# A change to a kernel

A Trainium2 kernel in raw Bass. Each change is traced through the code before it is run; then its result is given, and at the end why.

## The inputs

The reference program's inputs, by name, type and shape:

~~~text
L0_attn_x: float32 [4, 512, 128]
L0_attn_Wq: float32 [128, 128]
L0_attn_Wk: float32 [128, 128]
L0_attn_Wv: float32 [128, 128]
L0_attn_Wo: float32 [128, 128]
L0_ffn_Wqkv: float32 [6, 128, 3072]
L0_ffn_q_scale: float32 [6, 64]
L0_ffn_k_scale: float32 [6, 64]
L0_ffn_Wo: float32 [6, 1024, 128]
L0_ffn_ln_g: float32 [6, 128]
L0_ffn_ln_b: float32 [6, 128]
L0_ffn_W1: float32 [6, 128, 682]
L0_ffn_b1: float32 [6, 682]
L0_ffn_W2: float32 [6, 341, 128]
L0_ffn_b2: float32 [6, 128]
~~~

## The kernel

This version passes the check below. Parts that the changes do not touch are left out, as marked.

~~~python
import numpy as np
import concourse.bass as bass
from concourse import mybir
from contextlib import ExitStack
F32 = mybir.dt.float32
F16 = mybir.dt.float16
BF16 = mybir.dt.bfloat16
ALU = mybir.AluOpType
ACT = mybir.ActivationFunctionType
AX = mybir.AxisListType
P = 128
DIM = 128
BATCHES, SEQ = 4, 512
TOKENS = BATCHES * SEQ
DEPTH = 6
HEADS, DH, WIN = 16, 64, 32
INNER = HEADS * DH
PAIRS = HEADS // 2
TILES = SEQ // P
WPT = P // WIN
KEYS = 2 * WIN
CH = 512
HPC = CH // DH
W_SCALE = 64.0
# ... lines 25 to 29 left out
GH, GD = 16, 8
HPG = 4
GROUPS = GH // HPG
# ... lines 33 to 42 left out
def build(nc, x_in, gWq, gWk, gWv, gWo, Wqkv, q_scale, k_scale, Wo, ln_g, ln_b, W1, b1, W2, b2,
          rope_in, ident_in, mask_in, slot_in, sel_in, out):
    ctx = ExitStack()
    with ctx:
        def sb(name, shape, dt=F32):
            return ctx.enter_context(nc.sbuf_tensor(name, shape, dt))
# ... lines 49 to 56 left out
        slot = sb("slot", [P, 2])
        sel = sb("sel", [P, 2, GROUPS, P])
        resid = sb("resid", [P, BATCHES, SEQ])
        xs = sb("xs", [P, BATCHES, SEQ])
        w_stage = sb("w_stage", [P, 3 * INNER])
        w_hi = sb("w_hi", [P, 3 * INNER], F16)
        w_lo = sb("w_lo", [P, 3 * INNER], F16)
# ... lines 64 to 70 left out
        in_hi = sb("in_hi", [P, WIN + SEQ], F16)
        in_lo = sb("in_lo", [P, WIN + SEQ], F16)
# ... lines 73 to 77 left out
        t1 = sb("t1", [P, 2, CH])
        t2 = sb("t2", [P, 2, CH])
        rot = sb("rot", [P, 2, CH])
        qkn = sb("qkn", [P, 1, 4, CH])
        qT = sb("qT", [P, 2, PAIRS, P])
        kT = sb("kT", [P, 2, PAIRS, WIN + P])
        vw = sb("vw", [P, TILES, WPT, CH])
# ... lines 85 to 90 left out
        oT = sb("oT", [P, PAIRS, SEQ])
        f_in = sb("f_in", [P, SEQ])
        xc = sb("xc", [P, SEQ])
        sqd = sb("sqd", [P, SEQ])
# ... lines 95 to 99 left out
        gel = sb("gel", [P, 2, SEQ])
        hid = sb("hid", [P, 3, SEQ])
        ps = [ctx.enter_context(nc.psum_tensor(f"ps{i}", [P, 512], F32)) for i in range(8)]
        proj, tr, sc, ov = ps[0:2], ps[2:4], ps[4:6], ps[6:8]
        def sem(name):
            return ctx.enter_context(nc.semaphore(name))
# ... lines 106 to 171 left out
        def wait_apart(eng, semaphore, value):
            eng.wait_ge(semaphore, value)
# ... lines 174 to 176 left out
        xtok = vw[:, :, :, :].rearrange("p a w c -> p (a w c)")[:, 0:n_x * DIM].rearrange("p (t d) -> p t d", d=DIM)
        gw_in = rope_tmp = w_stage[:, 0:4 * P].rearrange("p (k c) -> p k c", k=4)
# ... lines 179 to 181 left out
        with nc.Block() as block:
            @block.sync
            def _(sp):
# ... lines 185 to 193 left out
                sp.dma_start(slot[:, :], slot_in).then_inc(loaded, 16)
# ... lines 195 to 209 left out
            def _(pe):
                pe.wait_ge(loaded, 160)
                for g in range(4):
                    if g >= 2:
                        pe.wait_ge(init_act, g - 1)
                    for i in range(4):
                        last = pe.transpose(tr[g % 2][:, i * P:(i + 1) * P], xtok[:, 4 * g + i, :], ident[:, :])
                    last.then_inc(init_pe, 1)
                pe.wait_ge(init_act, 3)
                for i in range(4):
                    last = pe.transpose(tr[0][:, i * P:(i + 1) * P], gw_in[:, i, :], ident[:, :])
                last.then_inc(init_pe, 1)
            @block.scalar
            def _(act):
                for g in range(4):
                    act.wait_ge(init_pe, g + 1)
                    act.activation(resid[:, g, :], tr[g % 2][:, :], ACT.Copy).then_inc(init_act, 1)
                act.wait_ge(init_pe, 5)
                act.activation(gwT[:, :, :], tr[0][:, :].rearrange("p (k c) -> p k c", k=4), ACT.Copy)
                act.activation(veps[:, 0:1], ident[:, 0:1], ACT.Copy).then_inc(init_act, 1)
# ... lines 230 to 232 left out
        def norm_block(add_half, normed):
            base = Norm.n
            Norm.n += BATCHES
            with nc.Block() as block:
                @block.vector
                def _(dve):
                    for b in range(BATCHES):
                        k = 5 * (base + b)
                        if add_half:
                            dve.scalar_tensor_tensor(resid[:, b, :], xs[:, b, :], 0.5, resid[:, b, :],
                                                     ALU.mult, ALU.add).then_inc(ln_dve, 1)
                        else:
                            dve.engine_nop().then_inc(ln_dve, 1)
                        if not normed:
                            for _i in range(4):
                                dve.engine_nop().then_inc(ln_dve, 1)
                            continue
# ... lines 250 to 253 left out
                        dve.tensor_scalar(veps[:, :], proj[1][:, 0:TILES], LN_EPS, None, ALU.add).then_inc(ln_dve, 1)
                        dve.wait_ge(ln_pool, base + b + 1)
                        dve.tensor_tensor(diag[:, :, :], ident[:, :].unsqueeze(1).broadcast_to([P, TILES, P]),
                                          rstd[:, :].unsqueeze(2).broadcast_to([P, TILES, P]),
                                          ALU.mult).then_inc(ln_dve, 1)
                        dve.wait_ge(ln_pe, 3 * (base + b) + 3)
                        dve.tensor_tensor(xs[:, b, :], xc[:, :], proj[0][:, :], ALU.mult).then_inc(ln_dve, 1)
# ... lines 261 to 274 left out
                def _(pe):
                    for b in range(BATCHES):
# ... lines 277 to 280 left out
                        for i in range(TILES):
                            last = pe.matmul(proj[1][:, i:i + 1], sqd[:, i * P:(i + 1) * P], mean_w[:, 0:1],
                                             start=True, stop=True)
                        last.then_inc(ln_pe, 1)
# ... lines 285 to 287 left out
        def stack(half):
            L0 = half * DEPTH
            def dma_block(sp):
                with sp.Fori(0, DEPTH) as l:
                    L = l + L0
                    sp.wait_ge(dve_wlo, layer_done(L - 1, 5, 6))
                    sp.dma_start(w_stage[:, :], Wqkv[bass.ds(l, 1), :, :].rearrange("a p n -> p (a n)")).then_inc(w_loaded, 16)
# ... lines 295 to 314 left out
            def pe_program(pe):
# ... lines 316 to 318 left out
                def tqk(T, p, cs, n):
                    for c in cs:
                        tr_fill(n + c)
                        pe.wait_ge(dve_qkn, tile_done(T, c, 4))
                        for i in range(4):
                            last = pe.transpose(tr[c % 2][:, i * P:(i + 1) * P], qkn[:, 0, c, i * P:(i + 1) * P], ident[:, :])
                        last.then_inc(pe_tqk, 1)
# ... lines 326 to 329 left out
                def a_qk(T, s, c, free):
                    for sm, v in free:
                        pe.wait_ge(sm, v)
                    cols = slice(WIN + s * P, WIN + (s + 1) * P)
                    three_pass(proj[c % 2][:, :], cols, lambda w: w[:, c * CH:(c + 1) * CH]).then_inc(pe_qk, 1)
                def values(T, s, windows, free=()):
                    for sm, v in free:
                        pe.wait_ge(sm, v)
                    for j in windows:
# ... lines 339 to 342 left out
                        cols = slice(WIN * (WPT * s + j), WIN * (WPT * s + j) + KEYS)
                        for par in range(2):
                            last = three_pass(proj[j % 2][par * KEYS:(par + 1) * KEYS, :], cols,
                                              lambda w: w[:, 2 * INNER:].rearrange("p (n a d) -> p n a d", a=2, d=DH)[:, :, par, :])
                        last.then_inc(pe_v, 1)
                def scores(T, s, par, n, free):
# ... lines 349 to 355 left out
                    pe.matmul(sc[par][:, :], identb[:, :],
                              maskb[:, 1 if s == 0 else 0, :].unsqueeze(1).broadcast_to([P, HPC, KEYS]),
                              start=True, stop=False, skip_group_check=True)
                    r = slice(par * DH, (par + 1) * DH)
                    for pair in range(PAIRS):
                        for w in range(WPT):
                            last = pe.matmul(sc[par][w * WIN:(w + 1) * WIN, pair * KEYS:(pair + 1) * KEYS],
                                             qT[r, p, pair, w * WIN:(w + 1) * WIN],
                                             kT[r, p, pair, w * WIN:w * WIN + KEYS],
                                             start=False, stop=True, skip_group_check=True)
                    last.then_inc(pe_s, 1)
                def tprob(T, p, n):
                    pe.wait_ge(act_exp, tile_done(T))
                    for g in range(2):
                        tr_fill(n + g)
                        for i in range(4):
                            last = pe.transpose(tr[g][:, i * P:(i + 1) * P],
                                                prob[:, p, 4 * g + i, :, :].rearrange("q a k -> q (a k)"), ident[:, :])
                        last.then_inc(pe_tp, 1)
                def outputs(T, v, par, n):
# ... lines 376 to 378 left out
                    r = slice(par * KEYS, (par + 1) * KEYS)
                    for pair in range(PAIRS):
                        for w in range(WPT):
                            last = pe.matmul(ov[par][w * WIN:(w + 1) * WIN, pair * DH:(pair + 1) * DH],
                                             pT[r, pair, w * WIN:(w + 1) * WIN], vw[r, v, w, pair * DH:(pair + 1) * DH],
                                             start=True, stop=True, skip_group_check=True)
                    last.then_inc(pe_pv, 1)
                def tout(T, n):
                    pe.wait_ge(dve_on, tile_done(T, 1, 2))
                    for g in range(2):
                        tr_fill(n + g)
                        for i in range(4):
                            last = pe.transpose(tr[g][:, i * P:(i + 1) * P],
                                                on[:, 4 * g + i, :, :].rearrange("q a d -> q (a d)"), ident[:, :])
                        last.then_inc(pe_to, 1)
                def f_wo(B, free, n):
# ... lines 395 to 399 left out
                    for c in range(PAIRS):
                        last = pe.matmul(proj[1][:, :], wo_sb[:, c, :], oT[:, c, :], start=c == 0, stop=c == PAIRS - 1)
                    last.then_inc(pe_wo, 1)
# ... lines 403 to 406 left out
                def f_var(B, T):
                    pe.wait_ge(dve_sub, tile_done(T, 1, 2))
                    pe.wait_ge(act_sqd, batch_done(B))
                    for i in range(TILES):
                        last = pe.matmul(sc[1][:, i:i + 1], sqd[:, i * P:(i + 1) * P], mean_w[:, 0:1], start=True, stop=True)
                    last.then_inc(pe_var, 1)
# ... lines 413 to 417 left out
                def f_hid(B, f, free=(), parts=(0, 1)):
                    o, n = FCH[f]
                    pe.wait_ge(act_xg, batch_done(B))
                    for k in parts:
# ... lines 422 to 424 left out
                        elif free:
                            pe.wait_ge(*free[k])
                        pe.matmul(proj[k][0:n, :], w1_sb[:, bank + o:bank + o + n], xg[:, :], start=True, stop=True).then_inc(done, 1)
                def f_w2(B, T):
                    pe.wait_ge(dve_sub, tile_done(T, 0, 2))
                    pe.wait_ge(dve_hid, batch_done(B, 2, 3))
                    for f, (o, n) in enumerate(FCH):
                        last = pe.matmul(sc[0][:, :], w2_sb[0:n, f, :], hid[0:n, f, :], start=f == 0, stop=f == 2)
                    last.then_inc(pe_w2, 1)
                def step(L, new_layer, B, T, s, n, has_a, has1, has2, has3, ff, tail):
# ... lines 435 to 504 left out
                    elif ff and s == 2:
# ... lines 506 to 561 left out
            def act_program(act):
                def squares(T, c):
                    act.wait_ge(pe_qk, tile_done(T, c, 4))
                    act.wait_ge(dve_rot, tile_done(T - 1, c, 4))
                    act.activation(raw[:, c, :], proj[c % 2][:, :], ACT.Copy)
                    act.activation(sq[:, c, :], proj[c % 2][:, :], ACT.Square).then_inc(act_sq, 1)
                def store_qk(T, s, cs):
                    p = s % 2
                    act.wait_ge(pe_s, tile_done(T - 2, 1, 2))
                    for c in cs:
# ... lines 572 to 577 left out
                        act.activation(dst, src, ACT.Copy).then_inc(act_tr, 1)
# ... lines 579 to 582 left out
                def store_v(T, p, windows):
                    act.wait_ge(pe_pv, tile_done(T - TILES, 1, 2))
                    for j in windows:
                        act.wait_ge(pe_v, tile_done(T, j, 4))
                        act.activation(vw[:, p, j, :], proj[j % 2][:, :], ACT.Copy, scale=1.0 / W_SCALE).then_inc(act_v, 1)
                def store_out(T, B, s):
                    act.wait_ge(pe_wo, batch_done(B - 1))
                    for g in range(2):
                        act.wait_ge(pe_to, tile_done(T, g, 2))
                        act.activation(oT[:, 4 * g:4 * g + 4, s * P:(s + 1) * P],
                                       tr[g][:, :].rearrange("p (n t) -> p n t", n=4), ACT.Copy).then_inc(act_tr, 1)
                def store_prob(T):
                    act.wait_ge(pe_pv, tile_done(T - 1, 1, 2))
                    for g in range(2):
                        act.wait_ge(pe_tp, tile_done(T, g, 2))
                        act.activation(pT[:, 4 * g:4 * g + 4, :],
                                       tr[g][:, :].rearrange("p (n t) -> p n t", n=4), ACT.Copy).then_inc(act_tr, 1)
                def f_input(B, xb):
# ... lines 601 to 603 left out
                    act.activation(f_in[0:h, :], xs[0:h, xb, :], ACT.Copy).then_inc(act_fin, 1)
                    act.activation(f_in[h:DIM, 1:SEQ], xs[h:DIM, xb, 0:SEQ - 1], ACT.Copy).then_inc(act_fin, 1)
# ... lines 606 to 610 left out
                def f_affine(B):
                    act.wait_ge(dve_xn, batch_done(B))
                    act.wait_ge(pe_var, batch_done(B))
                    act.activation(xg[:, :], xn[:, :], ACT.Identity, bias=vec[:, 1:2], scale=vec[:, 0:1]).then_inc(act_xg, 1)
# ... lines 615 to 620 left out
                def split_in(B, xb):
# ... lines 622 to 624 left out
                    act.activation(in_hi[0:h, WIN:], xs[0:h, xb, :], ACT.Copy).then_inc(act_in, 1)
                    act.activation(in_hi[h:DIM, WIN + 1:], xs[h:DIM, xb, 0:SEQ - 1], ACT.Copy).then_inc(act_in, 1)
                def step(T, s, has_a, has1, has2, has3, ff, tail, B, xb, Lf):
# ... lines 628 to 655 left out
                    elif ff and s == 2:
# ... lines 657 to 668 left out
                def body(L, B, xb, new_layer, started, prev_xb=None, Lf=None):
                    if new_layer:
                        act.wait_ge(w_loaded, (L + 2) * 16)
                        act.wait_ge(pe_v, tile_done(B * TILES - 1, 3, 4))
                        for c in range(6):
                            act.activation(w_hi[:, c * CH:(c + 1) * CH], w_stage[:, c * CH:(c + 1) * CH], ACT.Copy,
                                           scale=W_SCALE).then_inc(act_whi, 1)
# ... lines 676 to 697 left out
            def dve_program(dve):
                def bc(ap, n):
                    return ap.unsqueeze(2).broadcast_to([P, HPC, n])
                def rotary(T, s, c):
# ... lines 702 to 706 left out
                    dve.tensor_reduce(n2[:, c, :], sq[:, c, :].rearrange("p (h d) -> p h d", d=DH),
                                      axis=AX.X, op=ALU.add).then_inc(dve_n2, 1)
                    dve.wait_ge(pool_add, tile_done(T, c - 2, 4))
                    src = raw[:, c, :].rearrange("p (h d) -> p h d", d=DH)
                    a1 = t1[:, b, :].rearrange("p (h d) -> p h d", d=DH)
# ... lines 712 to 714 left out
                    dve.tensor_tensor(a1, src, cos, ALU.mult)
                    dve.tensor_tensor(a2[:, :, 0:hd], src[:, :, hd:DH], sin[:, :, 0:hd], ALU.mult)
                    dve.tensor_tensor(a2[:, :, hd:DH], src[:, :, 0:hd], sin[:, :, hd:DH], ALU.mult).then_inc(dve_rot, 1)
                def normalise(T, s, c):
                    dve.wait_ge(pool_add, tile_done(T, c, 4))
                    dve.wait_ge(pool_r, tile_done(T, 2 * c + 1, 8))
                    dve.wait_ge(pe_tqk, tile_done(T - 1, c, 4))
                    dve.tensor_tensor(qkn[:, 0, c, :].rearrange("p (h d) -> p h d", d=DH),
                                      rot[:, c % 2, :].rearrange("p (h d) -> p h d", d=DH), bc(rn[:, c, :], DH),
                                      ALU.mult).then_inc(dve_qkn, 1)
# ... lines 725 to 734 left out
                def sums(T, p):
                    dve.wait_ge(act_exp, tile_done(T))
                    dve.wait_ge(dve_rs, tile_done(T - 2))
                    dve.tensor_reduce(psumr[:, p, :], prob[:, p, :, :, :].rearrange("q n a k -> q (n a) k"),
                                      axis=AX.X, op=ALU.add).then_inc(dve_sum, 1)
# ... lines 740 to 742 left out
                def out_norm(T, p):
                    dve.wait_ge(dve_rs, tile_done(T))
                    dve.wait_ge(pe_to, tile_done(T - 1, 1, 2))
                    for par in range(2):
                        dve.wait_ge(pe_pv, tile_done(T, par, 2))
                        dve.tensor_tensor(on[:, :, par, :], ov[par][:, :].rearrange("q (n d) -> q n d", d=DH),
                                          bc(rsum[:, p, :].rearrange("q (n a) -> q n a", a=2)[:, :, par], DH),
                                          ALU.mult).then_inc(dve_on, 1)
                def f_resid1(B, xb):
                    dve.wait_ge(pe_wo, batch_done(B))
                    dve.tensor_tensor(xs[:, xb, :], xs[:, xb, :], proj[1][:, :], ALU.add).then_inc(dve_x1, 1)
# ... lines 754 to 757 left out
                def f_veps(B):
                    dve.wait_ge(pe_var, batch_done(B))
                    dve.wait_ge(pool_rstd, batch_done(B - 1))
                    dve.tensor_scalar(veps[:, :], sc[1][:, 0:TILES], LN_EPS, None, ALU.add).then_inc(dve_veps, 1)
                def f_diag(B):
                    dve.wait_ge(pool_rstd, batch_done(B))
                    dve.wait_ge(pe_rep, batch_done(B - 1))
                    dve.tensor_tensor(diag[:, :, :], ident[:, :].unsqueeze(1).broadcast_to([P, TILES, P]),
                                      rstd[:, :].unsqueeze(2).broadcast_to([P, TILES, P]), ALU.mult).then_inc(dve_diag, 1)
                def f_scale(B):
                    dve.wait_ge(pe_rep, batch_done(B))
                    dve.wait_ge(act_sqd, batch_done(B))
                    dve.tensor_tensor(xn[:, :], xc[:, :], sc[0][:, :], ALU.mult).then_inc(dve_xn, 1)
                def f_gated(B, fs):
                    dve.wait_ge(pe_w2, batch_done(B - 1))
                    for f in fs:
# ... lines 774 to 776 left out
                        dve.scalar_tensor_tensor(hid[0:n, f, :], proj[1][0:n, :], b1_sb[0:n, 0, f:f + 1], gel[0:n, f % 2, :],
                                                 ALU.add, ALU.mult).then_inc(dve_hid, 1)
                def f_resid2(B, xb):
                    dve.wait_ge(pe_w2, batch_done(B))
                    dve.wait_ge(act_fin, batch_done(B, 1, 2))
                    dve.scalar_tensor_tensor(xs[:, xb, :], sc[0][:, :], vec[:, 2:3], xs[:, xb, :], ALU.add, ALU.add).then_inc(dve_x2, 1)
                def split_in(B, xb):
                    h = DIM // 2
                    dve.wait_ge(act_in, batch_done(B, 1, 2))
                    dve.tensor_tensor(in_lo[0:h, WIN:], xs[0:h, xb, :], in_hi[0:h, WIN:], ALU.subtract).then_inc(dve_in, 1)
                    dve.tensor_tensor(in_lo[h:DIM, WIN + 1:], xs[h:DIM, xb, 0:SEQ - 1], in_hi[h:DIM, WIN + 1:], ALU.subtract).then_inc(dve_in, 1)
                def step(T, s, has_a, has1, has2, ff, tail, B, xb, tail_xb):
# ... lines 789 to 791 left out
                    def norm(*cs):
                        for c in cs:
                            if has_a:
                                normalise(T, s, c)
                    if s in (0, 4):
                        if has2:
# ... lines 798 to 800 left out
                            normalise(T - 1, 3, 2)
                            out_norm(T - 3, (s - 3) % 2)
                            normalise(T - 1, 3, 3)
# ... lines 804 to 839 left out
                def body(L, B, xb, new_layer, started, prev_xb=None, tail_xb=None):
                    if new_layer:
                        for c in range(6):
                            dve.wait_ge(act_whi, layer_done(L, c, 6))
                            dve.scalar_tensor_tensor(w_lo[:, c * CH:(c + 1) * CH], w_stage[:, c * CH:(c + 1) * CH], W_SCALE,
                                                     w_hi[:, c * CH:(c + 1) * CH], ALU.mult, ALU.subtract).then_inc(dve_wlo, 1)
                    split_in(B, xb)
                    if new_layer:
                        dve.wait_ge(t_loaded, (L + 1) * (16 * T_DMAS))
                        dve.wait_ge(dve_rot, tile_done(B * TILES - 1, 3, 4))
                        for s in range(TILES):
                            dve.tensor_tensor(table[:, s, :, :], rope[:, s, :, :], qks[:, :, :], ALU.mult).then_inc(dve_tab, 1)
                        dve.wait_ge(dve_tab, layer_done(L, TILES - 1, TILES))
                    for s in range(4):
                        step(B * TILES + s, s, True, started or s >= 1, started or s >= 2, started >= 1, started >= 2,
                             B, prev_xb, tail_xb)
                body(L0, L0 * BATCHES, 0, True, 0)
                body(L0, L0 * BATCHES + 1, 1, False, 1, 0)
                with dve.Fori(2, BATCHES) as b:
                    body(L0, b + L0 * BATCHES, bass.ds(b, 1), False, 2, bass.ds(b - 1, 1), bass.ds(b - 2, 1))
                with dve.Fori(1, DEPTH) as l:
                    L = l + L0
                    body(L, L * BATCHES, 0, True, 2, BATCHES - 1, BATCHES - 2)
                    with dve.Fori(1, BATCHES) as b:
                        body(L, L * BATCHES + b, bass.ds(b, 1), False, 2, bass.ds(b - 1, 1), bass.ds((b + BATCHES - 2) & (BATCHES - 1), 1))
                B = (L0 + DEPTH) * BATCHES
                Te = B * TILES
                step(Te, 4, False, True, True, False, True, B, None, BATCHES - 2)
                step(Te + 1, 5, False, False, True, False, True, B, None, None)
                f_resid2(B - 2, BATCHES - 2)
                f_resid1(B - 1, BATCHES - 1)
                f_centre(B - 1)
                f_veps(B - 1)
                f_diag(B - 1)
                f_scale(B - 1)
                f_gated(B - 1, (0, 1, 2))
                f_resid2(B - 1, BATCHES - 1)
            def pool_program(pool):
                passed[pool] = passed_pool
                def chunk(T, c):
                    b = c % 2
                    pool.wait_ge(dve_n2, tile_done(T, c, 4))
                    wait_apart(pool, pool_r, tile_done(T - 1, 2 * c + 1, 8))
                    pool.tensor_scalar(n2f[:, c, :], n2[:, c, :], NORM_FLOOR, None, ALU.max).then_inc(pool_r, 1)
                    pool.wait_ge(pool_r, tile_done(T, 2 * c, 8))
                    pool.wait_ge(dve_qkn, tile_done(T - 1, c, 4))
                    pool.tensor_tensor(rn[:, c, :], n2f[:, c, :], half_neg[:, :], ALU.pow).then_inc(pool_r, 1)
                    pool.wait_ge(dve_rot, tile_done(T, c, 4))
                    pool.wait_ge(dve_qkn, tile_done(T, c - 2, 4))
                    pool.tensor_tensor(rot[:, c % 2, :], t1[:, b, :], t2[:, b, :], ALU.add).then_inc(pool_add, 1)
                def carry(T, s):
                    p = s % 2
                    wait_apart(pool, pe_s, tile_done(T - 2, 1, 2))
                    if s == 0:
                        pool.memset(kT[:, p, :, 0:WIN], 0.0).then_inc(pool_carry, 1)
                    else:
                        pool.tensor_copy(kT[:, p, :, 0:WIN], kT[:, 1 - p, :, P:P + WIN]).then_inc(pool_carry, 1)
                def f_rstd(B):
                    pool.wait_ge(dve_veps, batch_done(B))
                    pool.wait_ge(dve_diag, batch_done(B - 1))
                    pool.tensor_tensor(rstd[:, :], veps[:, :], half_neg[:, 0:TILES], ALU.pow).then_inc(pool_rstd, 1)
                def body(B, first):
                    T0 = B * TILES
                    for s in range(4):
                        T = T0 + s
                        chunk(T, 0)
                        chunk(T, 1)
                        if s:
                            fills = n_half + 4 if first and s == 1 else n_half + (B - L0 * BATCHES) * 32 + (8 * s - 8)
                            pool.wait_ge(act_tr, fills + TR_LEAD)
                        carry(T, s)
                        chunk(T, 2)
                        chunk(T, 3)
                        if s == 3 and not first:
                            f_rstd(B - 1)
                n_half = half * (8 * DEPTH * LAYER_TILES)
                body(L0 * BATCHES, True)
                with pool.Fori(1, DEPTH * BATCHES) as i:
                    body(i + L0 * BATCHES, False)
                f_rstd((L0 + DEPTH) * BATCHES - 1)
            with nc.Block() as block:
                block.sync(dma_block)
                block.tensor(pe_program)
                block.scalar(act_program)
                block.vector(dve_program)
                block.gpsimd(pool_program)
        g_pe_q, g_act_hi, g_dve_st = sem("g_pe_q"), sem("g_act_hi"), sem("g_dve_st")
        g_pe_v, g_act_v, g_pe_s, g_act_sig = sem("g_pe_v"), sem("g_act_v"), sem("g_pe_s"), sem("g_act_sig")
# ... lines 928 to 1058 stand in the diff
        stack(0)
        norm_block(True, True)
        global_attention()
        norm_block(False, True)
        stack(1)
        norm_block(True, False)
        fin_pe, fin_act, stored = sem("fin_pe"), sem("fin_act"), sem("stored")
        with nc.Block() as block:
            @block.tensor
            def _(pe):
                for g in range(4):
                    if g >= 2:
                        pe.wait_ge(fin_act, g - 1)
                    for i in range(4):
                        last = pe.transpose(tr[g % 2][:, i * P:(i + 1) * P], resid[:, g, i * P:(i + 1) * P], ident[:, :])
                    last.then_inc(fin_pe, 1)
            @block.scalar
            def _(act):
                for g in range(4):
                    act.wait_ge(fin_pe, g + 1)
                    act.activation(xtok[:, 4 * g:4 * g + 4, :], tr[g % 2][:, :].rearrange("p (t d) -> p t d", d=DIM),
                                   ACT.Copy).then_inc(fin_act, 1)
            @block.sync
            def _(sp):
                for g in range(4):
                    sp.wait_ge(fin_act, g + 1)
                    sp.dma_start(out[g, :, :].rearrange("(t p) d -> p t d", p=P), xtok[:, 4 * g:4 * g + 4, :]).then_inc(stored, 16)
                sp.wait_ge(stored, 64)
def rope_tables():
    f = np.float32
    half = np.arange(0, DH, 2, dtype=f)
    inv_freq = (f(1.0) / np.power(f(10000.0), half / f(DH))).astype(f)
    t = np.arange(SEQ, dtype=f)
    ang = (t[:, None] * inv_freq[None, :]).astype(f)
    base = ((half + f(0.4 * DH)) / f(1.4 * DH)).astype(f)
    power = ((t - SEQ // 2) / f(WIN // 2)).astype(f)
    scale = np.power(base[None, :].astype(np.float64), power[:, None])
    cos, sin = np.cos(ang.astype(np.float64)), np.sin(ang.astype(np.float64))
    rows = []
    for sc, mul in ((scale, 8.0), (1.0 / scale, 1.0)):
        c, s = cos * sc * mul, sin * sc * mul
        rows += [np.concatenate([c, c], -1), np.concatenate([-s, s], -1)]
    return np.stack(rows, 1).astype(f)
def window_masks():
    i = np.arange(WIN)[:, None] + WIN
    j = np.arange(KEYS)[None, :]
    m = np.where((i < j) | (i > j + WIN), MASKED, 0.0)
    inner = np.tile(m, (WPT, 1))
    first = inner.copy()
    first[:WIN, :WIN] = MASKED
    return np.ascontiguousarray(np.stack([inner, first], 1).astype(np.float32))
def slot_signs():
    r = (np.arange(P) // GD) % 4
    return np.ascontiguousarray(np.stack([-(r % 2 == 1), -(r >= 2)], 1).astype(np.float32) if False else
                                np.stack([np.where(r % 2 == 1, -1.0, 0.0), np.where(r >= 2, -1.0, 0.0)], 1).astype(np.float32))
def selectors():
    s = np.zeros((P, 2, GROUPS, P), np.float32)
    for g in range(GROUPS):
        for i in range(HPG):
            for d in range(GD):
                m = (HPG * g + i) * GD + d
                s[32 * i + d, 0, g, m] = 1.0
                s[32 * i + GD, 1, g, m] = 1.0
    return s
_INS = ['L0_attn_x', 'L0_attn_Wq', 'L0_attn_Wk', 'L0_attn_Wv', 'L0_attn_Wo', 'L0_ffn_Wqkv', 'L0_ffn_q_scale',
        'L0_ffn_k_scale', 'L0_ffn_Wo', 'L0_ffn_ln_g', 'L0_ffn_ln_b', 'L0_ffn_W1', 'L0_ffn_b1', 'L0_ffn_W2', 'L0_ffn_b2']
def kernel(**inputs):
    import concourse.bacc as bacc
    from concourse.bass_utils import run_bass_kernel_spmd
    nc = bacc.Bacc("TRN2", target_bir_lowering=False, num_devices=1)
    arrays, args = {}, []
    for name in _INS:
        arrays[f"in_{name}"] = np.ascontiguousarray(inputs[name])
    for name, a in (("rope", rope_tables()), ("ident", np.eye(P, dtype=np.float32)), ("mask", window_masks()),
                    ("slot", slot_signs()), ("sel", selectors())):
        arrays[f"const_{name}"] = a
    for name, a in arrays.items():
        args.append(nc.dram_tensor(name, a.shape, mybir.dt.from_np(a.dtype), kind="ExternalInput").ap())
    args.append(nc.dram_tensor("out", (BATCHES, SEQ, DIM), F32, kind="ExternalOutput").ap())
    build(nc, *args)
    r = run_bass_kernel_spmd(nc, [arrays], core_ids=[0])
    return r.results[0]["out"]
~~~

## The check

Each version is built for the chip and then run in the instruction-level simulator with its race detector on. The run must end, and the outputs must be finite and agree with the reference within bounds. A version can fail by a data race, a semaphore race, a deadlock, NaN or inf, wrong values, a read of memory that it has not written, or a refusal by the build. The simulator fills memory that was never written with NaN and refuses most reads of bytes that still belong to an earlier tile. The race detector takes semaphore waits and drains, with what follows from them, as order. Queue order serves between TensorE's matmuls and transposes, except in the row-tile case below; on another engine it does not order a compute instruction's write after an earlier compute instruction's read, whatever the distance. It also counts as data races, when nothing orders them, two engines on one PSUM bank and 32-partition quadrant, reads included; two matmuls from different row tiles of one tiling mode into one bank and quadrant; and two Pool instructions in which different Q7 cores both read or both write the same 16 partitions, the cores being counted from each operand's start partition. A wait on an engine's compute instruction covers its earlier compute instructions. Most reads of SBUF or PSUM bytes last written under another tensor's name are refused, padding included.

## Change 1, to the kernel above

~~~diff
--- before.py
+++ after.py
@@ -928,131 +928,195 @@
         g_pe_o, g_act_o, g_pe_nd, g_dve_r, g_pe_wo, g_dve_x = (sem(n) for n in ("g_pe_o", "g_act_o", "g_pe_nd", "g_dve_r", "g_pe_wo", "g_dve_x"))
         g_zero, g_act_w = sem("g_zero"), sem("g_act_w")
         def global_attention():
-            qk_hi = qkn[:, 0, :, :]
-            st = vw[:, :, :, :].bitcast(F16)
-            q_st = st[:, 0, :, 0:SEQ]
-            k_st = st[:, 1, :, 0:SEQ]
-            hi16 = qk_hi.bitcast(F16)
-            vaug = w_stage[:, 0:TILES * GH * 32].rearrange("p (t h c) -> p t h c", t=TILES, h=GH)
+            hi16 = qkn[:, 0, :, :].bitcast(F16)
+            store = vw[:, :, :, :].rearrange("p a w c -> p (a w c)")
+            n_q, n_k, n_v = GROUPS * SEQ // 2, GROUPS * HPG * SEQ // 2, TILES * GH * 32
+            q_st = store[:, 0:n_q].bitcast(F16).rearrange("p (g t) -> p g t", g=GROUPS)
+            k_st = store[:, n_q:n_q + n_k].bitcast(F16).rearrange("p (g i t) -> p g i t", g=GROUPS, i=HPG)
+            vaug = [w_stage[:, 0:n_v].rearrange("p (t h c) -> p t h c", t=TILES, h=GH),
+                    store[:, n_q + n_k:n_q + n_k + n_v].rearrange("p (t h c) -> p t h c", t=TILES, h=GH)]
             sig = oT[:, 0:8, :].rearrange("p (a b) t -> p a b t", a=4)
             og = qT[:, :, :, :].rearrange("p a n t -> p (a n t)").rearrange("p (g t) -> p g t", g=GROUPS)
             gw_qk = rot[:, 0:2, :].rearrange("p k (g i r d) -> p k g i r d", g=GROUPS, i=HPG, r=4)
-            num = t1[:, 0, :]
             rden = t1[:, 1, :]
             den = t2[:, 0, :]
             att = t2[:, 1, :]
+            UNITS = GROUPS * TILES * 2
+            PER_GROUP = TILES * 2
+            STAGE_AT = {16: 0, 18: 1, 20: 2, 22: 3, 24: 4, 26: 5, 30: 6, 31: 7}
+            V_AT, ND_AT, WO_AT = 28, 7, 15
+            def unit(n):
+                b, u = divmod(n, UNITS)
+                return b, u // PER_GROUP, (u // 2) % TILES, u % 2
             with nc.Block() as block:
                 @block.gpsimd
                 def _(pool):
-                    pool.memset(vaug, 0.0).then_inc(g_zero, 1)
+                    for v in vaug:
+                        pool.memset(v, 0.0)
+                    pool.memset(k_st, 0.0).then_inc(g_zero, 1)
                     pool.wait_ge(g_zero, 1)
-                    pool.memset(vaug[:, :, :, GD:GD + 1], 1.0).then_inc(g_zero, 1)
+                    for v in vaug:
+                        last = pool.memset(v[:, :, :, GD:GD + 1], 1.0)
+                    last.then_inc(g_zero, 1)
                 @block.tensor
                 def _(pe):
-                    pe.wait_ge(g_zero, 2)
-                    pe.wait_ge(g_act_w, 1)
-                    for b in range(BATCHES):
-                        for g in range(GROUPS):
-                            for k in range(2):
-                                i = 8 * b + 2 * g + k
-                                if i >= 2:
-                                    pe.wait_ge(g_dve_st, i - 1)
-                                elif b:
-                                    pe.wait_ge(g_dve_x, b)
-                                if b and g == 0:
-                                    pe.wait_ge(g_dve_x, b)
-                                pe.matmul(ps[6 + k][:, :], gw_qk[:, k, g, :, :, :].rearrange("p i r d -> p (i r d)"),
-                                          xs[:, b, :], start=True, stop=True).then_inc(g_pe_q, 1)
-                        pe.wait_ge(g_dve_st, 8 * (b + 1) - 1)
+                    def project(b, j):
+                        g, k = divmod(j, 2)
+                        i = 8 * b + j
+                        if i >= 2:
+                            pe.wait_ge(g_dve_st, i - 1)
+                        if b >= 2 and j < 2:
+                            pe.wait_ge(g_dve_x, b - 1)
+                        if b and j == 6:
+                            pe.wait_ge(g_act_v, b + 1)
+                        pe.matmul(ps[6 + k][:, :], gw_qk[:, k, g, :, :, :].rearrange("p i r d -> p (i r d)"),
+                                  xs[:, b, :], start=True, stop=True).then_inc(g_pe_q, 1)
+                    def value(b):
+                        pe.wait_ge(g_dve_st, 8 * b + (5 if b else 7))
                         for t in range(TILES):
                             last = pe.matmul(ps[6][:, t * P:(t + 1) * P], xs[:, b, t * P:(t + 1) * P], gwT[:, 2, :],
                                              start=True, stop=True)
                         last.then_inc(g_pe_v, 1)
+                    def score(n):
+                        b, g, t, h = unit(n)
+                        pe.wait_ge(g_dve_st, 8 * b + 2 * g + 2)
+                        if n >= 2:
+                            pe.wait_ge(g_act_sig, n - 1)
+                        for j in range(2):
+                            i = 2 * h + j
+                            last = pe.matmul(ps[i][:, :], k_st[:, g, i, t * P:(t + 1) * P], q_st[:, g, :], start=True, stop=True)
+                        last.then_inc(g_pe_s, 1)
+                    def apply(n):
+                        b, g, t, h = unit(n)
                         pe.wait_ge(g_act_v, b + 1)
-                        pe.wait_ge(g_dve_st, 8 * (b + 1))
-                        units = [(g, t, h) for g in range(GROUPS) for t in range(TILES) for h in range(2)]
-                        def score(u):
-                            g, t, h = units[u]
-                            n = len(units) * b + u
-                            if n >= 2:
-                                pe.wait_ge(g_act_sig, n - 1)
-                            for j in range(2):
-                                i = 2 * h + j
-                                r = slice(32 * i, 32 * i + 32)
-                                last = pe.matmul(ps[i][:, :], k_st[r, g, t * P:(t + 1) * P], q_st[r, g, :], start=True, stop=True)
-                            last.then_inc(g_pe_s, 1)
-                        def apply(u):
-                            g, t, h = units[u]
-                            n = len(units) * b + u
-                            pe.wait_ge(g_act_sig, n + 1)
-                            if t == 0 and h == 0 and GROUPS * b + g >= 2:
-                                pe.wait_ge(g_act_o, GROUPS * b + g - 1)
-                            for j in range(2):
-                                i = 2 * h + j
-                                last = pe.matmul(ps[4 + g % 2][32 * i:32 * i + 32, :], vaug[:, t, HPG * g + i, :],
-                                                 sig[:, n % 4, j, :], start=t == 0, stop=t == TILES - 1,
-                                                 skip_group_check=True)
-                            last.then_inc(g_pe_o, 1)
-                        for u in range(len(units) + 2):
-                            if u < len(units):
-                                score(u)
-                            if u >= 2:
-                                apply(u - 2)
+                        pe.wait_ge(g_act_sig, n + 1)
+                        if t == 0 and h == 0 and GROUPS * b + g >= 2:
+                            pe.wait_ge(g_act_o, GROUPS * b + g - 1)
+                        for j in range(2):
+                            i = 2 * h + j
+                            last = pe.matmul(ps[4 + g % 2][32 * i:32 * i + 32, :], vaug[b % 2][:, t, HPG * g + i, :],
+                                             sig[:, n % 4, j, :], start=t == 0, stop=t == TILES - 1,
+                                             skip_group_check=True)
+                        last.then_inc(g_pe_o, 1)
+                    def gather(b):
                         pe.wait_ge(g_act_o, GROUPS * (b + 1))
-                        for k in range(2):
+                        pe.wait_ge(g_dve_st, 8 * min(b + 2, BATCHES))
+                        pe.wait_ge(g_act_v, min(b + 2, BATCHES))
+                        for k in (1, 0):
                             for g in range(GROUPS):
                                 last = pe.matmul(ps[6 + k][:, :], sel[:, k, g, :], og[:, g, :], start=g == 0, stop=g == GROUPS - 1)
                             last.then_inc(g_pe_nd, 1)
+                    def output(b):
                         pe.wait_ge(g_dve_r, 3 * (b + 1))
                         pe.matmul(ps[6][:, :], gwT[:, 3, :], att, start=True, stop=True).then_inc(g_pe_wo, 1)
+                    pe.wait_ge(g_zero, 2)
+                    pe.wait_ge(g_act_w, 1)
+                    for j in range(8):
+                        project(0, j)
+                    value(0)
+                    total = UNITS * BATCHES
+                    for n in range(total + 2):
+                        if n < total:
+                            score(n)
+                        if n >= 2:
+                            apply(n - 2)
+                        if n >= total:
+                            continue
+                        b, u = divmod(n, UNITS)
+                        if b and u == ND_AT:
+                            gather(b - 1)
+                        if b and u == WO_AT:
+                            output(b - 1)
+                        if b + 1 < BATCHES and u in STAGE_AT:
+                            project(b + 1, STAGE_AT[u])
+                        if b + 1 < BATCHES and u == V_AT:
+                            value(b + 1)
+                    gather(BATCHES - 1)
+                    output(BATCHES - 1)
                 @block.scalar
                 def _(act):
+                    def high(b, j):
+                        i = 8 * b + j
+                        act.wait_ge(g_pe_q, i + 1)
+                        if i >= 2:
+                            act.wait_ge(g_dve_st, i - 1)
+                        act.activation(hi16[:, i % 2, 0:SEQ], ps[6 + i % 2][:, :], ACT.Copy).then_inc(g_act_hi, 1)
+                    def value(b):
+                        act.wait_ge(g_pe_v, b + 1)
+                        if b >= 2:
+                            act.wait_ge(g_pe_o, UNITS * (b - 1))
+                        act.activation(vaug[b % 2][:, :, :, 0:GD], ps[6][:, :].rearrange("p (t h d) -> p t h d", t=TILES, h=GH),
+                                       ACT.Copy).then_inc(g_act_v, 1)
+                    def collect(b, g):
+                        act.wait_ge(g_pe_o, UNITS * b + PER_GROUP * (g + 1))
+                        if g == 0 and b:
+                            act.wait_ge(g_pe_nd, 2 * b)
+                        act.activation(og[:, g, :], ps[4 + g % 2][:, :], ACT.Copy).then_inc(g_act_o, 1)
                     for k in range(2):
                         for r in range(4):
                             last = act.activation(gw_qk[:, k, :, :, r, :],
                                                   gwT[:, k, :].rearrange("p (g i d) -> p g i d", g=GROUPS, i=HPG), ACT.Copy)
                     last.then_inc(g_act_w, 1)
-                    for b in range(BATCHES):
-                        for i in range(8 * b, 8 * b + 8):
-                            act.wait_ge(g_pe_q, i + 1)
-                            if i >= 2:
-                                act.wait_ge(g_dve_st, i - 1)
-                            act.activation(hi16[:, i % 2, 0:SEQ], ps[6 + i % 2][:, :], ACT.Copy).then_inc(g_act_hi, 1)
-                        act.wait_ge(g_pe_v, b + 1)
-                        act.activation(vaug[:, :, :, 0:GD], ps[6][:, :].rearrange("p (t h d) -> p t h d", t=TILES, h=GH),
-                                       ACT.Copy).then_inc(g_act_v, 1)
-                        for u in range(32):
-                            n = 32 * b + u
-                            act.wait_ge(g_pe_s, n + 1)
-                            if n >= 4:
-                                act.wait_ge(g_pe_o, n - 3)
-                            h = u % 2
-                            for j in range(2):
-                                last = act.activation(sig[:, n % 4, j, :], ps[2 * h + j][:, :], ACT.Sigmoid, scale=GD ** -0.5)
-                            last.then_inc(g_act_sig, 1)
-                            if u % 8 == 7:
-                                g = u // 8
-                                act.wait_ge(g_pe_o, n + 1)
-                                if g == 0 and b:
-                                    act.wait_ge(g_pe_nd, 2 * b)
-                                act.activation(og[:, g, :], ps[4 + g % 2][:, :], ACT.Copy).then_inc(g_act_o, 1)
+                    act.wait_ge(g_zero, 2)
+                    for j in range(8):
+                        high(0, j)
+                    value(0)
+                    for n in range(UNITS * BATCHES):
+                        b, g, t, h = unit(n)
+                        act.wait_ge(g_pe_s, n + 1)
+                        if n >= 4:
+                            act.wait_ge(g_pe_o, n - 3)
+                        for j in range(2):
+                            last = act.activation(sig[:, n % 4, j, :], ps[2 * h + j][:, :], ACT.Sigmoid, scale=GD ** -0.5)
+                        last.then_inc(g_act_sig, 1)
+                        u = n % UNITS
+                        if n > 2 and u % PER_GROUP == 2:
+                            collect(*divmod(n // PER_GROUP - 1, GROUPS))
+                        if u >= 1 and b + 1 < BATCHES:
+                            if u - 1 in STAGE_AT:
+                                high(b + 1, STAGE_AT[u - 1])
+                            if u - 1 == V_AT:
+                                value(b + 1)
+                        if u == UNITS - 1 and b + 1 < BATCHES:
+                            high(b + 1, STAGE_AT[u])
+                    collect(BATCHES - 1, GROUPS - 1)
                 @block.vector
                 def _(dve):
-                    for b in range(BATCHES):
-                        for i in range(8 * b, 8 * b + 8):
-                            k = i % 2
-                            g = (i // 2) % GROUPS
-                            dve.wait_ge(g_act_hi, i + 1)
-                            dve.scalar_tensor_tensor((q_st if k == 0 else k_st)[:, g, :], hi16[:, k, 0:SEQ], slot[:, k:k + 1],
-                                                     ps[6 + k][:, :], ALU.mult, ALU.add).then_inc(g_dve_st, 1)
-                        dve.wait_ge(g_pe_nd, 2 * b + 2)
+                    def split(b, j):
+                        g, k = divmod(j, 2)
+                        i = 8 * b + j
+                        dve.wait_ge(g_act_hi, i + 1)
+                        if b:
+                            dve.wait_ge(g_pe_s, UNITS * (b - 1) + PER_GROUP * (g + 1))
+                        if k == 0:
+                            dve.scalar_tensor_tensor(q_st[:, g, :], hi16[:, 0, 0:SEQ], slot[:, 0:1], ps[6][:, :],
+                                                     ALU.mult, ALU.add).then_inc(g_dve_st, 1)
+                        else:
+                            for h in range(HPG):
+                                r = slice(32 * h, 32 * h + 32)
+                                last = dve.scalar_tensor_tensor(k_st[r, g, h, :], hi16[r, 1, 0:SEQ], slot[r, 1:2], ps[7][r, :],
+                                                                ALU.mult, ALU.add)
+                            last.then_inc(g_dve_st, 1)
+                    def normalise(b):
+                        dve.wait_ge(g_pe_nd, 2 * b + 1)
                         dve.tensor_scalar(den, ps[7][:, :], SIG_EPS, None, ALU.add).then_inc(g_dve_r, 1)
                         dve.wait_ge(g_dve_r, 3 * b + 1)
                         dve.reciprocal(rden, den).then_inc(g_dve_r, 1)
                         dve.wait_ge(g_dve_r, 3 * b + 2)
+                        dve.wait_ge(g_pe_nd, 2 * b + 2)
                         dve.tensor_tensor(att, rden, ps[6][:, :], ALU.mult).then_inc(g_dve_r, 1)
                         dve.wait_ge(g_pe_wo, b + 1)
                         dve.tensor_tensor(resid[:, b, :], resid[:, b, :], ps[6][:, :], ALU.add).then_inc(g_dve_x, 1)
+                    dve.wait_ge(g_zero, 2)
+                    for j in range(8):
+                        split(0, j)
+                    for b in range(BATCHES):
+                        if b:
+                            normalise(b - 1)
+                        if b + 1 < BATCHES:
+                            for j in range(8):
+                                split(b + 1, j)
+                    normalise(BATCHES - 1)
                     dve.wait_ge(g_dve_x, BATCHES)
         norm_block(False, True)
         norm_block_done = None
~~~

### Trace

1. Hunks, in diff order.
 - Views: `store` is `vw` flattened; `q_st`, a four-slot-per-group `k_st` and `vaug[1]` lie in it, while `vaug[0]` stays in `w_stage`. `num` goes.
 - Schedule: `UNITS`=32, `PER_GROUP`=8, `STAGE_AT`, `V_AT`=28, `ND_AT`=7, `WO_AT`=15, `unit`.
 - Pool: memsets of both `vaug` and `k_st`; `g_zero` 1, then 2.
 - PE: `project`, `value`, `score`, `apply`, `gather`, `output` on ps0-7, with the next batch's projections inside the current batch.
 - ACT: `high`, `value`, `collect` placed between sigmoids.
 - DVE: `split` with four quadrant writes for k; `normalise` one batch late.

2. Space and views. `vw` is [128,4,4,512], 8192 fp32 per partition. `n_q`=1024, `n_k`=4096, `n_v`=2048; `vaug[1]` ends at 7168. `vaug[0]` takes 2048 of 3072 in `w_stage`. Bitcasts double 1024 to 4·512 and 4096 to 4·4·512 fp16. The three regions are disjoint, and each slice is contiguous before its bitcast.

3. First writers. Is a `k_st` byte read unwritten? The score matmul now takes all 128 rows of `k_st[:, g, i, ...]`, while `split` writes only rows 32h to 32h+31 of slot h. The rest is zero from `pool.memset(k_st, 0.0).then_inc(g_zero, 1)`. PE, ACT and DVE all have `wait_ge(g_zero, 2)` before touching these bytes. `q_st` rows of other heads are finite and meet zeros, so the sum still selects head i. Pool's ones wait on `g_zero` 1, whose increment sits on the third memset and covers the earlier two.

4. Operand rules for the quadrant `scalar_tensor_tensor`. Output, `hi16[r]`, `slot[r, 1:2]` and `ps[7][r, :]` start at one partition, 0/32/64/96. One tensor comes from PSUM, within the Trainium skill's PSUM page limit of one for VectorE. Only `last` increments `g_dve_st`, and a wait on it covers the three before.

5. Batch 0 prologue, banks 6 and 7. `project(0,2)` waits `g_dve_st` 1, so split 0 has read ps6, and split 0 followed `g_act_hi` 1. `project(0,7)` waits 6, split 5, the last ps7 user. `value(0)` waits 7, split 6, the last ps6 user. `high` for i waits `i - 1`, freeing `hi16[:, i%2]`. No two engines meet on a bank here.

6. Steady loop. `score(n)` waits `g_act_sig` n-1, so sigmoid n-2, on the same two banks, has finished. Sigmoid n waits `g_pe_o` n-3, so apply n-4 has released `sig[:, n % 4]`. `apply(n)` waits `g_act_sig` n+1. All contractions use 128 rows, so no row tiles mix; the four apply outputs occupy four quadrants of ps4 or ps5.

7. Collect timing. At ACT n=10, `collect(0,0)` waits `g_pe_o` 8; PE issues apply(7) at n=9, which needs only sigmoid 7. `apply(16)` starts group 2 on ps4 and waits `g_act_o` 1: collect(0,0). For global group G the wait is G-1, meaning group G-2 left that bank. At ACT n=34, collect(0,3) waits 32, and apply(31) sits at PE n=33.

8. Staging of batch 1. `project(1,0)` at n=16 waits `g_dve_st` 7, yet the last ps6 access was ACT's read in `value(0)`. Is that read ordered? Apply(0) at n=2 already waited `g_act_v` 1 on PE. `project(1,1)` waits 8, split(0,7).
 Overwriting `q_st[:, 0]`: split(1,0) waits `g_pe_s` 8, every batch 0 group 0 score. Split(1,6) waits 32, score(31).

9. The tight end, n=28 to 32. `value(1)` waits `g_dve_st` 13: split(1,4), needing `high` 4 (ACT u=25) and `g_pe_s` 24. `project(1,6)` at n=30 waits `g_act_v` 2; ACT does `value(1)` at n=29 after sigmoid 29, whose score PE issued at n=29. `project(1,7)` at n=31 waits 14: split(1,5), `high` 5 at ACT u=27. ACT at u=31 does sigmoid 31, `high` 6, `high` 7. PE reached score(31) first, so no cycle. Score(32) waits 10; score(56) waits 16, and of the score counts split(1,7) needs only `g_pe_s` 32.
 Key order: 16,18,20,22,24,26,30,31 gives j 0 to 7 on PE, and ACT and DVE keep the same order, so `g_pe_q`, `g_act_hi` and `g_dve_st` count correctly.

10. Gather and output of batch 0 at n=39 and 47. `gather(0)` waits `g_act_o` 4, `g_dve_st` 16, `g_act_v` 2: all ps6/ps7 readers of batch 1 staging are done. It writes ps7 first; DVE's `g_pe_nd` 1 admits the read of ps7 while PE writes ps6, another bank. `att` reads ps6 after `g_pe_nd` 2. `output(0)` waits `g_dve_r` 3 before writing ps6, and DVE adds after `g_pe_wo` 1.
 `project(2,0)` at n=48 waits `g_dve_x` 1, so that read is closed too.

11. Could DVE's late order hang? After splits(1) it enters normalise(0), which needs PE n=39 and 47. PE before those needs `g_dve_st` at most 16, already supplied. Splits(2) follow, and project(2,2) at n=52 onward needs only those. Batch 3 stages nothing: gather(2) and gather(3) wait `min(b + 2, BATCHES)`, that is 32 and 4, both reached. The tail's `collect(3,3)` waits 128; apply(127) is at loop n=129, before gather(3).

12. Reuse of SBUF buffers. `vaug[0]` for batch 2: ACT waits `g_pe_o` 32, all batch 0 applies. Batch 3 waits 64; batch 1 is the first use of `vaug[1]`. `og` at collect(1,0), n=42, waits `g_pe_nd` 2; gather(0) sits at n=39 and depends on nothing later. `den` is rewritten after DVE waited for the reciprocal; `rden` and `att` through `g_dve_r` 3, `output` and `g_pe_wo`. Each is closed by a semaphore chain rather than queue order.

13. Values. `slot` gives hi, lo, hi, lo for q and hi, hi, lo, lo for k, giving all four products. Value columns 0-7 and ones at 8 match `selectors`; k=1 in `(1, 0)` still lands in ps7, which `den` reads. The arithmetic is unchanged.

14. Weighing. No fault found. The riskiest access is batch 1 staging into ps6 while earlier users may linger; `pe.wait_ge(g_act_v, b + 1)` in `apply` closes it, and `pe.wait_ge(g_dve_x, b - 1)` does so for later batches. Residual doubt lies in the builder's handling of the sliced bitcast. The forecast is a pass.

Verdict before the run: it passes the check (chance of passing: 88 in 100).

### Result

The version failed with a data race.

~~~text
PsumBankConflict: PSUM bank conflict (core 0): PE WRITE(ps6) and the earlier DVE READ(ps6) both use PSUM bank 6, partitions 0-31, and nothing orders them: the earlier instruction is DVE instruction #3146 and engine PE is only synchronized with DVE instructions through #3145.
Prior Instruction I-12519 : DVE TensorTensor wait:S[g_pe_wo]>=3 out=[dt.float32@resid_set+1024:[[2048, 128], [1, 512]]] in=[dt.float32@resid_set+1024:[[2048, 128], [1, 512]], dt.float32@ps6_set:[[512, 128], [1, 512]]] op=AluOpType.add  update:S[g_dve_x]++1
Current Instruction I-11690 :  PE Matmult out=[dt.float32@ps6_set:[[512, 128], [1, 512]]] in=[dt.float32@qT_set:[[2048, 128], [1, 512]], dt.float32@sel_set:[[1024, 128], [1, 128]]] start_tensor_calc=True stop_tensor_calc=False tile_size=(128, 128) tile_position=(0, 0) 
~~~

## Trying a fix

The message's earlier instruction is DVE #3146, the `resid` addition of `normalise(2)`: it waits `g_pe_wo` 3 and reads ps6. The PE write takes `og` (in `qT`) and `sel`, with start on and stop off: the first ps6 matmul of `gather(3)`. `output(2)` waited `g_dve_r` 9, which covers #3145, the `att` product, but not the addition. The waits of `gather(3)`, on `g_act_o` 16, `g_dve_st` 32 and `g_act_v` 4, all concern earlier work. Gathers 1 and 2 are covered because `project(2, 0)` and `project(3, 0)` wait `g_dve_x` 1 and 2; batch 3 stages no successor, so nobody waits for 3. The fault came with `if b >= 2 and j < 2:` as the only guard. `gather(b)` can itself wait `g_dve_x` b, which serves every batch after the first.

~~~diff
--- before.py
+++ after.py
@@ -1003,4 +1003,6 @@
                         pe.wait_ge(g_dve_st, 8 * min(b + 2, BATCHES))
                         pe.wait_ge(g_act_v, min(b + 2, BATCHES))
+                        if b:
+                            pe.wait_ge(g_dve_x, b)
                         for k in (1, 0):
                             for g in range(GROUPS):
~~~

`g_dve_x` 3 is raised by the conflicting read, so the last gather now follows it; gathers 1 and 2 repeat waits already met. No cycle arises: `normalise(2)` needs only `gather(2)`, `output(2)` and the batch 3 splits, all issued by PE earlier. No count or space changes. ps7 is already closed by `g_dve_r` 9. A second fault hidden behind this one, in values or the final norm, is the remaining risk and looks small. Chance of passing: 93 in 100.

The patched version passed the check.

The run confirms that `g_dve_x` b before each later gather orders the add of `normalise(2)` before the last gather, and the check found no second fault; on a chip the patched version was not run. It cures the fault, repeating waits already met at b=1 and 2. The last ps7 write now waits too, though only ps6 needs it. The forecast says of the batch 3 splits "all issued by PE earlier"; they are DVE instructions. "all concern earlier work" fails for `g_act_o` 16, raised by `collect(3,3)` after `output(2)`.

## Why change 1 failed

Two engines on one PSUM bank and quadrant need order even when one only reads; the check states this rule. The Trainium skill's PSUM page says that such an overlap raises `PSUM_COLLISION` on the chip. Before the change, `if b and g == 0:` with `pe.wait_ge(g_dve_x, b)` gave it at every batch after the first. The hazard is real, though sixteen units lie between, so actual overlap is unlikely.

The trace in hindsight. Step 10 looked at batch 0 alone, and is true there: "`project(2,0)` at n=48 waits `g_dve_x` 1, so that read is closed too". That closes only batch 0's add. Step 14 spoke only of staging: "`pe.wait_ge(g_dve_x, b - 1)` does so for later batches". That holds for the staging of batches 2 and 3 but not for the last gather, so its "No fault found" was false. The assumption that a later `project` always follows was never tested at the last batch.

Step 11 held the facts: "Batch 3 stages nothing", and the last gather's counts, 32 and 4. It used them only against a hang. Substituting b=3 in `gather` shows that its DVE count, 32, is met before `normalise(2)` runs. Its ACT counts can carry order from DVE through ACT's own `g_dve_st` waits in `high`, which reach at most 30 and so stop before `normalise(2)`, or through PE, whose wait that reaches furthest into DVE's work is the one in `output(2)`, which stops short of the add.

The residual doubt about the sliced bitcast was misplaced: the message shows a built program running to the last gather. The other counts rechecked, such as 13 for `value(1)` and 16 for `score(56)`, hold.

To carry over. When a bank's release wait sits in a stage that runs one batch ahead, check the last batch, where that stage is skipped, and list the values each semaphore wait reaches before and after the change.
